# A change to a kernel

A Trainium2 kernel in raw Bass. Each change is traced through the code before it is run; then its result is given, and at the end why.

## The inputs

The reference program's inputs, by name, type and shape:

~~~text
x: float32 [625, 256]
src: int32 [20000]
dst: int32 [20000]
L0_gnn_attn_l: float32 [256]
L0_gnn_attn_r: float32 [256]
L0_gnn_fe_W1: float32 [512, 4]
L0_gnn_fe_b1: float32 [4]
L0_gnn_fe_g1: float32 [4]
L0_gnn_fe_be1: float32 [4]
L0_gnn_fe_m1: float32 [4]
L0_gnn_fe_v1: float32 [4]
L0_gnn_fe_W2: float32 [4, 256]
L0_gnn_fe_b2: float32 [256]
L0_gnn_fe_g2: float32 [256]
L0_gnn_fe_be2: float32 [256]
L0_gnn_fe_m2: float32 [256]
L0_gnn_fe_v2: float32 [256]
L0_gnn_fn_W1: float32 [512, 4]
L0_gnn_fn_b1: float32 [4]
L0_gnn_fn_g1: float32 [4]
L0_gnn_fn_be1: float32 [4]
L0_gnn_fn_m1: float32 [4]
L0_gnn_fn_v1: float32 [4]
L0_gnn_fn_W2: float32 [4, 256]
L0_gnn_fn_b2: float32 [256]
L0_gnn_fn_g2: float32 [256]
L0_gnn_fn_be2: float32 [256]
L0_gnn_fn_m2: float32 [256]
L0_gnn_fn_v2: float32 [256]
L0_ffn_router_w: float32 [32, 256]
L0_ffn_router_b: float32 [32]
L0_ffn_W1: float32 [32, 256, 64]
L0_ffn_b1: float32 [32, 64]
L0_ffn_W2: float32 [32, 64, 256]
L0_ffn_b2: float32 [32, 256]
L1_gnn_W: float32 [3, 256, 256]
L1_gnn_b: float32 [3, 256]
L1_ffn_W_gat: float32 [256, 16]
L1_ffn_att_src: float32 [4, 4]
L1_ffn_att_dst: float32 [4, 4]
L1_ffn_b_gat: float32 [16]
L1_ffn_ln_gamma: float32 [16]
L1_ffn_ln_beta: float32 [16]
L1_ffn_W1: float32 [4, 256, 512]
L1_ffn_b1: float32 [4, 512]
L1_ffn_W2: float32 [4, 512, 256]
L1_ffn_b2: float32 [4, 256]
L1_ffn_edge_index: int32 [2, 32768]
L2_gnn_W_heads: float32 [8, 64, 256]
L2_gnn_b_heads: float32 [8, 64]
L2_gnn_a_heads: float32 [8, 128]
L2_gnn_g_heads: float32 [8, 64]
L2_gnn_beta_heads: float32 [8, 64]
L2_gnn_W_out: float32 [256, 512]
L2_gnn_b_out: float32 [256]
L2_gnn_a_out: float32 [512]
L2_gnn_g_out: float32 [256]
L2_gnn_beta_out: float32 [256]
L2_ffn_Wg: float32 [256, 8]
L2_ffn_bg: float32 [8]
L2_ffn_bias: float32 [8]
L2_ffn_W1: float32 [8, 256, 512]
L2_ffn_b1: float32 [8, 512]
L2_ffn_W2: float32 [8, 512, 256]
L2_ffn_b2: float32 [8, 256]
L3_gnn_W_conv: float32 [256, 128]
L3_gnn_b_conv: float32 [128]
L3_gnn_W_lin: float32 [128, 256]
L3_gnn_b_lin: float32 [256]
L3_ffn_attention_mask: float32 [8, 1, 1, 128]
L3_ffn_wr: float32 [256, 1]
L3_ffn_br: float32 [1]
L3_ffn_w1: float32 [256, 1024]
L3_ffn_b1: float32 [1024]
L3_ffn_w2: float32 [1024, 256]
L3_ffn_b2: float32 [256]
~~~

## The kernel

This version passes the check below. Parts that the changes do not touch are left out, as marked.

~~~python
import numpy as np
N, P, J, D = 625, 125, 5, 256
E1, E2 = 20000, 32768
NT1, NT2 = E1 // 125, E2 // 128
FFN_TILES = [16, 16, 32, 8]
FFN_BASE = [0, 16, 32, 64]
FFN_EXPERTS = [32, 4, 8, 1]
ROW_SIZES = [("b", 520), ("g", 520), ("be", 520), ("m", 520), ("v", 520),
             ("router_b", 32), ("gcn_b2", 256),
             ("att_src", 16), ("att_dst", 16), ("b_gat", 16), ("ln_gamma", 16), ("ln_beta", 16),
             ("b_heads", 512), ("a_src", 512), ("a_dst", 512), ("g_heads", 512), ("beta_heads", 512),
             ("b_out", 256), ("a_out_src", 256), ("a_out_dst", 256), ("g_out", 256), ("beta_out", 256),
# ... lines 13 to 18 left out
W_SIZES = [("table", 14), ("fn_W1b", 4), ("router", 32), ("W_gat", 16), ("Wg", 8), ("wr", 1), ("W_conv", 128),
           ("W_heads", 512), ("gcn_W", 768)]
# ... lines 21 to 40 left out
def gnn_ffn_program(nc, a, out):
# ... lines 42 to 47 left out
    AX = mybir.AxisListType.X
# ... lines 49 to 52 left out
    with ctx:
        def sb(name, shape, dt=F32):
            return ctx.enter_context(nc.sbuf_tensor(name, shape, dt))
# ... lines 56 to 58 left out
        node_id = sb("node_id", [128, J])
        before8 = sb("before8", [P, 8, 8])
        before4 = sb("before4", [P, 4, 4])
        rev32 = sb("rev32", [P, 32])
        ones_row = sb("ones_row", [1, N])
        ones_col = sb("ones_col", [128, 1])
# ... lines 65 to 71 stand in the diff
        b2 = sb("b2", [32, 4, D])
        id1 = sb("id1", [P, 2, NT1])
        id2 = sb("id2", [128, 2, TOP])
        is_usual = sb("is_usual", [1, 3], I32)
        usual = sb("usual", [128, 3])
        zero16 = sb("zero16", [128, 128], BF16)
        X = sb("X", [P, J, D])
        XN = sb("XN", [P, J, D])
        XT = sb("XT", [128, 2, N])
        TT = sb("TT", [P, J, D])
# ... lines 82 to 90 left out
        big = sb("big", [128, 4, J * N])
        bounds = big[0:P, 2, 400:720].rearrange("p (a b) -> p a b", a=2)
        inside = big[0:P, 2, 720:880]
        inside2 = big[0:P, 2, 2000:2160]
        bounds2 = big[:, 2, 2200:2200 + 2 * TOP].rearrange("p (a b) -> p a b", a=2)
        key = big[:, 3, 0:NT2]
        top = big[:, 3, 300:300 + TOP]
        rest2 = big[:, 3, 500:500 + 2 * NT2].rearrange("p (a b) -> p a b", a=2)
        scr2 = big[:, 3, 1100:1100 + 2 * NT2].rearrange("p (a b) -> p a b", a=2)
# ... lines 100 to 102 left out
        HA = C2[:, :, :].rearrange("p j n -> p (j n)")[:, 0:J * 512].rearrange("p (j n) -> p j n", j=J)
        HB_ = C2T[:, :, :].rearrange("p j n -> p (j n)")[:, 0:J * 512].rearrange("p (j n) -> p j n", j=J)
# ... lines 105 to 108 left out
        idxrow = big[0:P, 1, 0:2000].bitcast(I32).rearrange("p (b c) -> p b c", b=2)
        idxrow16 = big[0:P, 1, 2000:3000].bitcast(F16).rearrange("p (b c) -> p b c", b=2)
        onehotT = big[0:P, 2:4, :].rearrange("p a c -> p (a c)")[:, 0:5000].bitcast(BF16).rearrange(
# ... lines 112 to 114 left out
        gT = big[0:30, 2:4, :].rearrange("p a c -> p (a c)")[:, 5000:6000].rearrange("p (b c) -> p b c", b=2)
# ... lines 116 to 121 left out
        in_TT = TT[:, :, :].rearrange("p j n -> p (j n)")
        foldS, foldT = in_TT[:, 0:520], in_TT[:, 520:1040]
        idx1 = big[0:P, 2, 0:2 * NT1].bitcast(I32).rearrange("p (a b) -> p a b", a=2)
        idx2 = big[:, 2, 1000:1000 + 2 * NT2].bitcast(I32).rearrange("p (a b) -> p a b", a=2)
        w2v = big[0:32, 0, 0:514].rearrange("p (a b) -> p a b", a=2)
        w2r = big[0:32, 0, 514:1028].rearrange("p (a b) -> p a b", a=2)
        w2h = big[0:32, 0, 1028:1285].bitcast(BF16).rearrange("p (a b) -> p a b", a=2)
        w2m = big[0:32, 0, 1285:1542].bitcast(BF16).rearrange("p (a b) -> p a b", a=2)
        w2s = sb("w2s", [32, 2, 257], BF16)
        hT = sb("hT", [32, 2, 500], BF16)
        EF = big[:, 2:4, :].rearrange("p a c -> p (a c)")[:, 0:2000].rearrange("p (b h c) -> p b h c", b=2, h=2)
        msg = big[0:P, 0, 0:4 * 257].rearrange("p (b c) -> p b c", b=4)
        msgr = big[0:P, 0, 1100:1100 + 4 * 257].rearrange("p (b c) -> p b c", b=4)
        msg16 = big[0:P, 1, 0:1548].bitcast(BF16).rearrange("p (b s c) -> p b s c", b=4, s=3)[:, :, :, 0:257]
# ... lines 136 to 139 left out
        grow16 = big[:, 0:2, :].rearrange("p a c -> p (a c)")[:, 0:5000].bitcast(BF16).rearrange(
            "p (e n) -> p e n", e=16)
        grow = big[:, 0:2, :].rearrange("p a c -> p (a c)")[:, 0:5000].rearrange("p (e n) -> p e n", e=8)
        gateT16 = big[0:32, 2, 0:313].bitcast(BF16)[:, 0:N]
        pair16 = big[0:32, 2, 320:1344].bitcast(BF16).rearrange("p (e c) -> p e c", e=16)
# ... lines 145 to 154 left out
        asrc = sb("asrc", [P, J, 8])
        adst = sb("adst", [P, J, 8])
# ... lines 157 to 161 left out
        wrow = big[0:P, 3, 0:N]
        PS = ctx.enter_context(nc.psum_tensor("PS", [128, 8, 512], F32))
# ... lines 164 to 166 left out
        def yv(j):
            return PS[0:P, 4 + j // 2, (j % 2) * 256:(j % 2) * 256 + 256]
        def blocks(ap):
            return ap.rearrange("p (b c) -> p b c", c=125)
        def row(name, p=P):
            o, s = ROW_AT[name]
            return rows[0:p, o:o + s]
        def wm(name, h):
            o, s = W_AT[name]
            return wmat[:, h, o:o + s]
        def mid_b(ap, n):
            return ap.unsqueeze(1).to_broadcast([ap.shape[0], n, ap.shape[1]])
        def last_b(ap, n):
            return ap.unsqueeze(2).to_broadcast([ap.shape[0], ap.shape[1], n])
        names = """consts usual_ready usual_psum usual_known rest_onehot rest_used x_in idx_in l0_in rest_in out_done
# ... lines 182 to 186 left out
            logit_in edge_exp h1_ready
            hT_psum hT_sb fe_psum ef_act ef_dve fn1_psum fn1_read h2_ready
            hT2_psum hT2_sb fn2_psum msg_ready msg_hi msg_rest msg_mid msg_lo msg_used edges_done
            deg_ready deg_std b_ready bt_psum bt_act bt_dve
            t_ready t_act t_dve agg_psum h_act h_dve last_psum
# ... lines 192 to 198 stand in the diff
        S = {n: ctx.enter_context(nc.semaphore(n)) for n in names}
        idx_row_in = [ctx.enter_context(nc.semaphore(f"idx_row_in{u}")) for u in range(2)]
        w_in = [ctx.enter_context(nc.semaphore(f"w_in{u}")) for u in range(4)]
        def chunk_loops(eng, body, usual_order):
            if not usual_order:
                body(0, lambda u: range(J))
                body(1, lambda u: range(J))
                with eng.Fori(2, 20) as i:
                    body(i, lambda u: range(J))
                return
            for m in range(J):
# ... lines 210 to 214 left out
                else:
                    body(4 * m, at(4 * m))
                    with eng.Fori(4 * m + 1, 4 * m + 3) as i:
# ... lines 218 to 222 left out
        def _(sp):
            sp.dma_start(X[:], a["x"].rearrange("(j p) d -> p j d", p=P)).then_inc(S["x_in"], 16)
            sp.dma_start(idx2, a["idx2"]).then_inc(S["idx_in"], 16)
            sp.dma_start(idx1, a["idx1"]).then_inc(S["idx_in"], 16)
            sp.dma_start(bounds, a["bounds"].rearrange("a b -> (a b)").unsqueeze(0).to_broadcast([P, 2 * NT1])
                         .rearrange("p (a b) -> p a b", a=2)).then_inc(S["idx_in"], 16)
            sp.dma_start(bounds2, a["bounds2"].rearrange("a b -> (a b)").unsqueeze(0).to_broadcast([128, 2 * TOP])
                         .rearrange("p (a b) -> p a b", a=2)).then_inc(S["idx_in"], 16)
            sp.dma_start(wmat[:], a["wmat"]).then_inc(S["l0_in"], 16)
            sp.dma_start(w2rows[:], a["w2rows"]).then_inc(S["l0_in"], 16)
# ... lines 233 to 239 stand in the diff
                sp.dma_start(wtile[:, u, :], a["wffn"][u]).then_inc(w_in[u], 16)
            def id_rows(i, first):
                for u in range(2):
                    if not first:
                        sp.wait_ge(S["rows_cast"], 2 * i + u - 1)
                    sp.dma_start(idxrow[:, u, :], a["idxrow"][ds(2 * i + u, 1), :].to_broadcast([P, 1000])
                                 ).then_inc(idx_row_in[u], 16)
            sp.wait_ge(S["edge_max_ready"], 1)
            id_rows(0, True)
            with sp.Fori(1, 20) as i:
                id_rows(i, False)
            with sp.Fori(1, {2: 4, 3: 4, 4: 8, 5: 8, 6: 16, 7: 16, 8: 18}.get(STOP, 2)) as i:
                for u in range(4 if STOP > 1 else 0):
                    sp.wait_ge(S["y_used"], 4 * i + u - 3)
                    sp.dma_start(wtile[:, u, :], a["wffn"][ds(4 * i + u, 1), :, :].rearrange("a p c -> p (a c)")
                                 ).then_inc(w_in[u], 16)
            sp.wait_ge(S["x_final"], 1)
            sp.dma_start(out.rearrange("(j p) d -> p j d", p=P), X[:]).then_inc(S["out_done"], 16)
            sp.wait_ge(S["out_done"], 16)
        @block.gpsimd
        def _(pool):
            g = nc.gpsimd
            step = [0]
            def link(ins):
                step[0] += 1
                ins.then_inc(S["pool_step"], 1)
                pool.wait_ge(S["pool_step"], step[0])
# ... lines 267 to 310 left out
            with pool.Fori(0, 19) as i:
# ... lines 312 to 315 left out
            tri = big[0:P, 0, :]
# ... lines 317 to 325 left out
        def _(act):
            s = nc.scalar
            def layernorm(k):
# ... lines 329 to 331 left out
                s.copy(blocks(XT[:, 0, :]), wide(0)).then_inc(S["xt_sb"], 1)
# ... lines 333 to 364 left out
            with act.Fori(2, 19) as i:
# ... lines 366 to 369 left out
            s.activation(EX, EX, ACT.Exp).then_inc(S["edge_exp"], 1)
# ... lines 371 to 378 left out
            def loop_a(i, last):
                for u in range(2):
                    if not (last and u == 1):
                        edge_hT(2 * i + u + 1, 1 - u)
                    edge_relu(2 * i + u, u)
            loop_a(0, False)
            with act.Fori(1, 19) as i:
                loop_a(i, False)
            loop_a(19, True)
# ... lines 388 to 407 left out
            with act.Fori(1, 19) as i:
# ... lines 409 to 412 left out
            def gate_rows(n, done):
                tiles = 16 if n == 0 else FFN_EXPERTS[n]
                dst = grow16 if n == 0 else grow
                for e in range(0, tiles, 2):
                    act.wait_ge(S["gr_psum"], done + e + 1)
                    s.copy(blocks(dst[:, e, :]), wide(0)).then_inc(S["gr_act"], 1)
            def hidden(n, func):
# ... lines 420 to 429 left out
                with act.Fori(1, T // 4) as i:
                    body(i, False)
            act.wait_ge(S["rest_in"], 64)
# ... lines 433 to 447 left out
            for l in range(3):
                act.wait_ge(S["t_ready"], l + 1)
                s.copy(TT[:, 0:2, :], tps[:, 0:512].rearrange("p (j c) -> p j c", c=D)).then_inc(S["t_act"], 1)
                if l < 2:
                    act.wait_ge(S["agg_psum"], 2 * l + 1)
                    s.activation(blocks(XT[:, 0, :]), wide(0), ACT.Relu,
# ... lines 454 to 457 left out
            def z(b):
                return big[0:P, b, :].rearrange("p (j n) -> p j n", j=J)
            def scores(h):
                act.wait_ge(S["rows2_psum"], 2 * h + 1)
                for j in range(J):
                    ins = s.activation(blocks(z(h)[:, j, :]), wide(0, P), ACT.Relu,
                                       bias=asrc[:, j, h:h + 1])
                ins.then_inc(S["gat_sum"], 1)
            def exps(h):
                act.wait_ge(S["gat_sub"], h + 1)
                for j in range(J):
                    ins = s.activation(z(h)[:, j, :], z(h)[:, j, :], ACT.Exp, bias=pa02[:, j, h:h + 1])
                ins.then_inc(S["gat_exp"], 1)
            scores(0)
            for h in range(4):
                if h < 3:
                    scores(h + 1)
# ... lines 475 to 478 left out
            s.activation(s32a[:, :, 0:4], s32a[:, :, 0:4], ACT.Exp).then_inc(S["sm_out"], 1)
# ... lines 480 to 484 left out
            act.wait_ge(S["s_ready"], 1)
            s.activation(esrc[:], asrc[:], ACT.Exp, scale=-0.2).then_inc(S["esrc_ready"], 1)
            def head_relu(h):
                act.wait_ge(S["head_row"], h + 1)
                if h >= 4:
                    act.wait_ge(S["head_psum"], h - 3)
                for j in range(J):
                    ins = s.activation(blocks(z(h % 4)[:, j, :]), wide(2 * (h % 2), P), ACT.Relu,
                                       bias=adst[:, j, h:h + 1])
                ins.then_inc(S["relu_act"], 1)
            def head_exp(h):
                act.wait_ge(S["relu_dve" if h % 2 else "relu_act"], h // 2 + 1)
                for j in range(J):
                    ins = s.activation(z(h % 4)[:, j, :], z(h % 4)[:, j, :], ACT.Exp, scale=-0.8,
                                       bias=nb02[:, j, h:h + 1])
                ins.then_inc(S["head_exp"], 1)
            head_relu(0)
            for h in range(8):
                if h % 2 and h < 7:
                    head_relu(h + 1)
                head_exp(h)
# ... lines 506 to 512 stand in the diff
                s.copy(blocks(x2t[:, k, :]), wide(0)).then_inc(S["x2_act"], 1)
            act.wait_ge(S["so_ready"], 1)
            s.activation(esrc[:, :, 0], asrc[:, :, 0], ACT.Exp, scale=-0.2).then_inc(S["esrc_ready"], 1)
            act.wait_ge(S["o_row"], 1)
            for j in range(J):
                ins = s.activation(blocks(z(0)[:, j, :]), wide(0, P), ACT.Relu, bias=adst[:, j, 0:1])
            ins.then_inc(S["relu_act"], 1)
            act.wait_ge(S["relu_act"], 5)
            for j in range(J):
                ins = s.activation(z(0)[:, j, :], z(0)[:, j, :], ACT.Exp, scale=-0.8, bias=nb02[:, j, 0:1])
            ins.then_inc(S["o_exp"], 1)
            act.wait_ge(S["hln_var"], 2)
            s.activation(std[:], veps[:], ACT.Sqrt).then_inc(S["hln_std"], 1)
            act.wait_ge(S["oelu_in"], 1)
            s.activation(XN[:], XN[:], ACT.Exp).then_inc(S["oelu_exp"], 1)
            if STOP <= 5:
                return
            layernorm(5)
            act.wait_ge(S["sm_in"], 2)
            s.activation(s32a[:, :, 0:8], s32a[:, :, 0:8], ACT.Exp).then_inc(S["sm_out"], 1)
            gate_rows(2, 20)
            hidden(2, ACT.Relu)
            if STOP <= 6:
                return
            layernorm(6)
            act.wait_ge(S["t_ready"], 4)
            s.copy(TT[:, :, 0:128], PS[0:P, 4:6, :].rearrange("p b c -> p (b c)")[:, 0:640].rearrange(
                "p (j c) -> p j c", c=128)).then_inc(S["t_act"], 1)
            act.wait_ge(S["agg_psum"], 5)
            s.activation(blocks(XT[:, 0, :]), wide(0), ACT.Identity, bias=cols[:, COL_CONV:COL_CONV + 1]
# ... lines 543 to 550 left out
        def _(pe):
            mm = nc.tensor.matmul
            idn = ident[0:P, 0:P]
            def layernorm(k):
                pe.wait_ge(S["ln_rows"], J * (k + 1))
                for h in range(2):
                    for j in range(J):
                        ins = nc.tensor.transpose(wide(2 * h)[:, j, :], XN[:, j, h * 128:h * 128 + 128], idn)
                    ins.then_inc(S["xt_psum"], 1)
                pe.wait_ge(S["xt_sb"], 2 * (k + 1))
            def project(name, outs, done):
                for j in range(J):
                    for h in range(2):
                        ins = mm(outs[j], XT[:, h, j * P:j * P + P], wm(name, h), start=(h == 0), stop=(h == 1))
                ins.then_inc(done, 1)
            def spread(b, col, p, done):
                for j in range(J):
                    ins = mm(wide(b, p)[:, j, :], col(j), idn, start=True, stop=True)
# ... lines 569 to 572 left out
            project("table", [PS[0:P, 4, 16 * j:16 * j + 14] for j in range(J)], S["table_ready"])
            def clear(banks):
                for b in banks:
                    mm(PS[0:P, b, 0:500], zero16[:, 0:P], zero16[:, 0:1].to_broadcast([128, 500]), start=True,
                       stop=False, skip_group_check=True)
            def count(t, u, rows_, nodes, ready="onehot_ready", used="onehot_used"):
                pe.wait_ge(S[ready], t + 1)
                for m in nodes:
                    w = onehot[0:rows_, u, 1, m * P:m * P + P]
                    mm(PS[0:P, m, 0:500], w, onehot[0:rows_, u, 0, 0:500], start=False, stop=False,
                       skip_group_check=True)
                    b, c = (5, m * P) if m < 4 else (6, 0)
                    ins = mm(PS[0:P, b, c:c + P], w, onehot[0:rows_, u, 0, 500:625], start=False, stop=False,
# ... lines 586 to 588 left out
            mm(PS[0:1, 7, 0:3], ones_col[:], usual[:], start=True, stop=True).then_inc(S["usual_psum"], 1)
# ... lines 590 to 594 left out
            with pe.If(none_left < 1):
                with pe.Fori(0, NT2 // 4) as i:
                    for u in range(4):
                        count(4 * i + u, u, 128, range(J), "rest_onehot", "rest_used")
            with pe.If(even2 > 0):
                for r in range(0, TOP, 8):
                    with pe.Fori(r // 4, r // 4 + 2) as i:
                        for u in range(4):
                            count(4 * i + u, u, 128, usual_node_tiles2(r))
            with pe.Else():
                with pe.Fori(0, TOP // 4) as i:
# ... lines 606 to 609 left out
            with pe.If(flag > 0):
                for m in range(J):
# ... lines 612 to 614 left out
                    with pe.Fori(t0 // 4 + 1, t0 // 4 + TILES_PER_NODE_TILE // 4 - 1) as i:
# ... lines 616 to 620 left out
            with pe.Else():
                with pe.Fori(0, NT1 // 4) as i:
# ... lines 623 to 627 left out
            def gather(i, nodes):
                for u in range(2):
# ... lines 630 to 634 left out
                    for n, (sd, j) in enumerate(sides):
                        ins = mm(PS[0:30, u, 0:500], tab16[:, sd, j, :, :].rearrange("p a b -> p (a b)"),
# ... lines 637 to 640 left out
            def turn(t, u):
# ... lines 642 to 644 left out
                mm(PS[0:P, 2 + u, 0:30], gT[:, u, 0:P], ident[0:30, 0:30], start=True, stop=True)
# ... lines 646 to 655 left out
            def edge_transpose(t, u, first):
                if not first:
                    pe.wait_ge(S["hT_sb"], t - 1)
                for q in range(4):
                    ins = mm(hTp[u][:, q, :], hs16[:, ds(4 * t + q, 1), :].rearrange("p a c -> p (a c)"),
                             ident16[0:P, 0:P], start=True, stop=True)
                ins.then_inc(S["hT_psum"], 1)
            def edge_up(t, u, first):
# ... lines 664 to 667 left out
                for h in range(2):
                    ins = mm(PS[:, 2 + 2 * u + h, 0:500], w2s[:, 0, h * 128:h * 128 + 128], hT[:, u, :],
# ... lines 670 to 683 left out
            def loop_a(i, first, last):
                for u in range(2):
                    t = 2 * i + u
                    if not (last and u == 1):
                        edge_transpose(t + 1, 1 - u, first and u == 0)
                    edge_up(t, u, first)
                    if not (first and u == 0):
                        edge_down(t - 1, 1 - u, first)
# ... lines 692 to 753 left out
            def gate_rows(n, done):
# ... lines 755 to 761 left out
                for e in range(16 if n == 0 else E):
                    if e >= 2:
                        pe.wait_ge(S["gr_dve" if e % 2 else "gr_act"], done // 2 + e // 2)
                    if n == 0:
                        for c0, c1 in ((0, 4), (4, 5)):
                            ins = mm(wide(2 * (e % 2))[:, c0:c1, :], pair16[:, e, :], gateT16[:, c0 * P:c1 * P],
# ... lines 768 to 775 left out
            def ffn(n):
                base, T, E = FFN_BASE[n], FFN_TILES[n], FFN_EXPERTS[n]
                def up(i, u, first):
# ... lines 779 to 782 left out
                    for c0, c1 in ((0, 4), (4, 5)):
                        for h in range(2):
                            ins = mm(wide(2 * (u % 2))[:, c0:c1, :], wtile[:, u, h * 128:h * 128 + 128],
                                     XT[:, h, c0 * P:c1 * P], start=(h == 0), stop=(h == 1))
                    ins.then_inc(S["h_psum"], 1)
                src, ready = (hidg, S["h_gated"]) if n < 3 else (hid, S["h_sb"])
                def down(i, u, first):
                    t = base + 4 * i + u
                    pe.wait_ge(ready, t + 1)
                    for j in range(J):
                        ins = mm(yv(j), src[:, u % 2, j * P:j * P + P], wtile[:, u, 256:512],
                                 start=first and j % 2 == 0, stop=False, skip_group_check=True)
                    ins.then_inc(S["y_used"], 1)
                def body(i, first, last):
                    for u in range(4):
                        if u < 3:
                            up(i, u + 1, first and u == 0)
                        elif not last:
# ... lines 801 to 804 left out
                if T > 8:
                    with pe.Fori(1, T // 4 - 1) as i:
# ... lines 807 to 809 left out
                for j in range(J):
                    ins = mm(yv(j), lhs[0:E, j * P:j * P + P], b2[0:E, n, :], start=False, stop=True,
                             skip_group_check=True)
                ins.then_inc(S["y_ready"], 1)
            pe.wait_ge(S["rest_in"], 64)
            small = [PS[0:P, 7, 32 * j:32 * j + 32] for j in range(J)]
            layernorm(1)
            project("router", small, S["logits_ready"])
# ... lines 818 to 822 left out
            b1 = big[0:P, 2, :].rearrange("p (j n) -> p j n", j=J)
            for i in range(10):
                src = b1 if i < 5 else C2
                if i >= 2:
                    pe.wait_ge(S["bt_dve" if i % 2 else "bt_act"], i // 2)
                for j in range(J):
                    ins = nc.tensor.transpose(wide(2 * (i % 2), P)[:, j, :], src[:, j, (i % 5) * P:(i % 5) * P + P], idn)
# ... lines 830 to 833 left out
            def aggregate(h, width, done):
                for c0, c1 in ((0, 4), (4, 5)):
                    for i in range(J):
                        ins = mm(wide(2 * h)[:, c0:c1, :], TT[:, i, h * 128:h * 128 + 128], AH[:, i, c0 * P:c1 * P],
                                 start=(i == 0), stop=(i == J - 1))
                ins.then_inc(done, 1)
            for l in range(3):
# ... lines 841 to 843 left out
                for j in range(J):
                    for h in range(2):
                        o = W_AT["gcn_W"][0] + l * D
                        ins = mm(yv(j), XT[:, h, j * P:j * P + P], wmat[:, h, o:o + D], start=(h == 0), stop=(h == 1))
# ... lines 848 to 853 left out
                else:
                    for j in range(J):
                        for i in range(J):
                            ins = mm(yv(j), AH[:, i, j * P:j * P + P], TT[:, i, :], start=(i == 0), stop=(i == J - 1))
# ... lines 858 to 860 left out
            def z(b):
                return big[0:P, b, :].rearrange("p (j n) -> p j n", j=J)
            layernorm(3)
            project("W_gat", [v[:, 0:16] for v in small], S["gat_h"])
            pe.wait_ge(S["gat_a"], 1)
            for h in range(4):
                if h >= 2:
                    pe.wait_ge(S["row_read"], h - 1)
                spread(2 * (h % 2), lambda j: asrc[:, j, h:h + 1].to_broadcast([P, P]), P, S["row_psum"])
            pe.wait_ge(S["gat_a"], 2)
            def two_rows(h):
                if h:
                    pe.wait_ge(S["gat_sum"], h)
                spread(0, lambda j: adst[:, j, h:h + 1].to_broadcast([P, P]), P, S["rows2_psum"])
# ... lines 875 to 878 left out
            for h in range(4):
# ... lines 880 to 882 left out
                for i in range(J):
                    for j in range(J):
                        ins = mm(PS[0:P, 7, (i * 4 + h) * 5:(i * 4 + h) * 5 + 5], z(h)[:, j, i * P:i * P + P],
                                 hx[:, j, h, :], start=(j == 0), stop=(j == J - 1))
                ins.then_inc(S["gat_mm"], 1)
            gate_rows(1, 16)
            ffn(1)
# ... lines 890 to 902 stand in the diff
                    head_row(h + 2)
                pe.wait_ge(S["head_mul"], h + 1)
                if h >= 2:
                    pe.wait_ge(S["head_out"], h - 1)
                for i in range(J):
                    for j in range(J):
                        ins = mm(PS[0:P, 4 + h % 2, i * 64:i * 64 + 64], z(h % 4)[:, j, i * P:i * P + P],
                                 HA[:, j, h * 64:h * 64 + 64], start=(j == 0), stop=(j == J - 1))
                ins.then_inc(S["head_psum"], 1)
            pe.wait_ge(S["x2_ready"], 1)
            x2t = big[:, 3, 0:2500].rearrange("p (k n) -> p k n", k=4)
            for k in range(4):
                if k >= 2:
                    pe.wait_ge(S["x2_dve" if k % 2 else "x2_act"], k // 2)
                for j in range(J):
                    ins = nc.tensor.transpose(wide(2 * (k % 2))[:, j, :], HB_[:, j, k * 128:k * 128 + 128], idn)
                ins.then_inc(S["x2_psum"], 1)
            pe.wait_ge(S["x2_act"], 2)
# ... lines 921 to 927 stand in the diff
            pe.wait_ge(S["o_mul"], 1)
            for i in range(J):
                for j in range(J):
                    ins = mm(yv(i), z(0)[:, j, i * P:i * P + P], TT[:, j, :], start=(j == 0), stop=(j == J - 1))
            ins.then_inc(S["o_psum"], 1)
# ... lines 933 to 935 left out
            project("Wg", [v[:, 0:8] for v in small], S["logits_ready"])
# ... lines 937 to 942 left out
            project("W_conv", [tps[:, 128 * j:128 * j + 128] for j in range(J)], S["t_ready"])
# ... lines 944 to 946 left out
            for j in range(J):
                ins = mm(yv(j), XT[:, 0, j * P:j * P + P], wlin[:], start=True, stop=True)
# ... lines 949 to 952 left out
            project("wr", [PS[0:P, 7, j:j + 1] for j in range(J)], S["logits_ready"])
# ... lines 954 to 960 left out
        def _(dve):
            v = nc.vector
            step = [0]
            def link(ins):
                step[0] += 1
                ins.then_inc(S["vector_step"], 1)
                dve.wait_ge(S["vector_step"], step[0])
# ... lines 968 to 972 left out
            def moments(src):
                for j in range(J):
                    ins = v.bn_stats(stats[:, j, :], src(j))
# ... lines 976 to 979 left out
            def layernorm(k):
# ... lines 981 to 984 left out
                for j in range(J):
                    ins = v.tensor_scalar(XN[:, j, :], X[:, j, :], mv[:, j, 0:1], rstd[:, j:j + 1], ALU.subtract,
# ... lines 987 to 989 left out
                v.tensor_copy(blocks(XT[:, 1, :]), wide(2)).then_inc(S["xt_sb"], 1)
# ... lines 991 to 994 left out
            v.tensor_scalar_add(foldS, row("v"), EPS).then_inc(S["fold_var"], 1)
            dve.wait_ge(S["fold_std"], 1)
            link(v.reciprocal(foldS, foldS))
            link(v.tensor_tensor(foldS, foldS, row("g"), ALU.mult))
            link(v.tensor_tensor(foldT, row("b"), row("m"), ALU.subtract))
            link(v.tensor_tensor(foldT, foldT, foldS, ALU.mult))
            link(v.tensor_tensor(foldT, foldT, row("be"), ALU.add))
            for n, o in ((0, 4), (1, 264)):
                link(v.tensor_tensor(w2v[:, n, 0:D], w2rows[:, n, :], foldS[0:32, o:o + D], ALU.mult))
                link(v.scalar_tensor_tensor(out=w2v[:, n, 0:D], in0=foldT[0:32, o:o + D], scalar=part[:, 3:4],
                                            in1=w2v[:, n, 0:D], op0=ALU.mult, op1=ALU.add))
                link(v.tensor_copy(w2v[:, n, D:D + 1], part[:, 3:4]))
# ... lines 1007 to 1022 left out
            link(v.tensor_reduce(usual[0:P, 0:1], inside, AX, ALU.min))
# ... lines 1024 to 1042 left out
            link(v.tensor_reduce(usual[:, 1:2], key, AX, ALU.max))
# ... lines 1044 to 1050 left out
            v.tensor_reduce(usual[:, 2:3], s_ge, AX, ALU.min).then_inc(S["usual_ready"], 1)
# ... lines 1052 to 1062 left out
            with dve.If(none_left < 1):
# ... lines 1064 to 1072 left out
                with dve.Fori(1, NT2 // 4) as i:
# ... lines 1074 to 1077 left out
            with dve.Fori(1, TOP // 4) as i:
                for u in range(4):
                    onehots(id2, 4 * i + u, u, 128, (0, 1), 4 * i + u - 3)
            with dve.Fori(0, NT1 // 4) as i:
                for u in range(4):
                    onehots(id1, 4 * i + u, u, P, (0, 1), 4 * i + u + TOP - 3)
            def z(b):
                return big[0:P, b, :].rearrange("p (j n) -> p j n", j=J)
# ... lines 1086 to 1088 left out
            def masked_max(dst, mask, scratch, scores):
                for j in range(J):
                    ins = v.tensor_tensor_reduce(out=blocks(scratch[:, j, :]), in0=blocks(mask[:, j, :]), in1=scores,
                                                 scale=1.0, scalar=-3e38, op0=ALU.add, op1=ALU.max, accum_out=dst[j])
# ... lines 1093 to 1103 left out
            def add_parts(t, u):
                dve.wait_ge(S["gT_psum"], t + 1)
                v.tensor_reduce(GS[:, ds(4 * t, 4), :], PS[0:P, 2 + u, 0:120].rearrange(
                    "p (q a b) -> p q a b", q=4, b=3), AX, ALU.add).then_inc(S["gather_read"], 1)
# ... lines 1108 to 1131 left out
            def stack(h, pre, o):
                link(v.tensor_tensor(h, pre, mid_b(foldS[0:P, o:o + 4], NT1), ALU.mult))
                link(v.tensor_tensor(h, h, mid_b(foldT[0:P, o:o + 4], NT1), ALU.add))
# ... lines 1135 to 1147 left out
            def edge_add(t, u):
                dve.wait_ge(S["fn1_psum"], t + 1)
                v.tensor_tensor(FR[:, ds(4 * t, 4), :], PS[0:P, 6 + u, 0:16].rearrange("p (q c) -> p q c", q=4),
                                GS[:, ds(4 * t, 4), 5:9], ALU.add).then_inc(S["fn1_read"], 1)
            def loop_a(i, first):
                for u in range(2):
# ... lines 1154 to 1161 stand in the diff
            stack(h2, FR, 260).then_inc(S["h2_ready"], 1)
            dve.wait_ge(S["edge_exp"], 1)
            def message(i, q, first):
                t = 8 * i + q
                onehots(id1, t, q % 4, P, (1,), None if first and q < 4 else TOP + NT1)
# ... lines 1167 to 1177 left out
            with dve.Fori(1, 20) as i:
# ... lines 1179 to 1183 left out
            for j in range(J):
                ins = v.scalar_tensor_tensor(out=XN[:, j, :], in0=PS[0:P, j, 0:D], scalar=s5a[:, j:j + 1],
                                             in1=XN[:, j, :], op0=ALU.mult, op1=ALU.add)
            link(ins)
            link(v.tensor_tensor(X[:], X[:], XN[:], ALU.add))
# ... lines 1189 to 1191 left out
            def gate_rows(n, done):
# ... lines 1193 to 1195 left out
                dst = grow16 if n == 0 else grow
# ... lines 1197 to 1201 left out
                for e in range(1, tiles, 2):
                    dve.wait_ge(S["gr_psum"], done + e + 1)
                    v.tensor_copy(blocks(dst[:, e, :]), wide(2)).then_inc(S["gr_dve"], 1)
                dve.wait_ge(S["gr_dve"], (done + tiles) // 2)
                dve.wait_ge(S["gr_act"], (done + tiles) // 2)
            def gating(n):
# ... lines 1208 to 1218 left out
                with dve.Fori(1, T // 4) as i:
                    body(i, False)
                dve.wait_ge(S["y_ready"], n + 1)
            def add_y():
                for j in range(J):
                    ins = v.tensor_tensor(X[:, j, :], X[:, j, :], yv(j), ALU.add)
                link(ins)
            def top_two(E, before, k):
# ... lines 1227 to 1236 left out
                link(v.tensor_reduce(rank, s3, AX, ALU.add))
                link(v.tensor_reduce(s5a[:], sc, AX, ALU.max))
# ... lines 1239 to 1243 left out
                link(v.tensor_reduce(s5a[:], sc, AX, ALU.add))
# ... lines 1245 to 1249 left out
            link(v.tensor_tensor(s32a[:], small, mid_b(row("router_b"), J), ALU.add))
            link(v.tensor_reduce(s5a[:], s32a[:], AX, ALU.max))
            link(v.tensor_tensor(s32b[:], s32a[:], last_b(s5a[:], 32), ALU.is_equal))
            link(v.tensor_tensor(s32b[:], s32b[:], mid_b(rev32[:], J), ALU.mult))
            link(v.tensor_reduce(s5a[:], s32b[:], AX, ALU.max))
# ... lines 1255 to 1257 left out
            for j in range(J):
                ins = v.scalar_tensor_tensor(out=X[:, j, :], in0=yv(j), scalar=0.0, in1=X[:, j, :], op0=ALU.max,
# ... lines 1260 to 1264 left out
            link(v.tensor_reduce(dinv[:], C1[:], AX, ALU.add))
# ... lines 1266 to 1286 left out
            for l in range(3):
                dve.wait_ge(S["t_ready"], l + 1)
                v.tensor_copy(TT[:, 2:5, :], tps[:, 512:1280].rearrange("p (j c) -> p j c", c=D)
                              ).then_inc(S["t_dve"], 1)
                if l < 2:
                    dve.wait_ge(S["agg_psum"], 2 * l + 2)
                    v.tensor_scalar(blocks(XT[:, 1, :]), wide(2), cols[:, COL_GCN + 2 * l + 1:COL_GCN + 2 * l + 2],
                                    0.0, ALU.add, ALU.max).then_inc(S["h_dve"], 1)
            dve.wait_ge(S["last_psum"], 1)
            for j in range(J):
                ins = v.tensor_tensor(XN[:, j, :], yv(j), row("gcn_b2"), ALU.add)
            link(ins)
            link(v.scalar_tensor_tensor(out=X[:], in0=XN[:], scalar=0.0, in1=X[:], op0=ALU.max, op1=ALU.add))
# ... lines 1300 to 1305 left out
            for name, dst in (("att_src", asrc), ("att_dst", adst)):
                link(v.tensor_tensor(s32a[:, :, 0:16], small[:, :, 0:16], mid_b(row(name), J), ALU.mult))
                link(v.tensor_reduce(dst[:, :, 0:4], s32a[:, :, 0:16].rearrange("p j (h e) -> p j h e", h=4), AX,
# ... lines 1309 to 1316 left out
            link(v.tensor_tensor(mx[:], mx[:], adst[:, :, 0:4], ALU.add))
            link(v.scalar_tensor_tensor(out=mx[:], in0=mx[:], scalar=0.2, in1=mx[:], op0=ALU.mult, op1=ALU.max))
            link(v.tensor_scalar(pa02[:], asrc[:, :, 0:4], 0.2, None, ALU.mult))
            v.scalar_tensor_tensor(out=bmax[:], in0=adst[:, :, 0:4], scalar=0.2, in1=mx[:], op0=ALU.mult,
# ... lines 1321 to 1345 left out
            link(v.tensor_tensor(g16, g16, mid_b(row("b_gat"), J), ALU.add))
# ... lines 1347 to 1354 left out
            link(v.tensor_tensor(g16, g16, mid_b(row("ln_gamma"), J), ALU.mult))
            link(v.tensor_tensor(g16, g16, mid_b(row("ln_beta"), J), ALU.add))
            link(v.tensor_reduce(s32a[:, :, 0:4], g16.rearrange("p j (h e) -> p j e h", h=4), AX, ALU.add))
            link(v.tensor_scalar(s32a[:, :, 0:4], s32a[:, :, 0:4], 0.25, None, ALU.mult))
            top_two(4, before4, 1)
            gate_rows(1, 16)
            gating(1)
            add_y()
            if STOP <= 4:
# ... lines 1364 to 1378 stand in the diff
                v.tensor_tensor(HB_[:, :, h * 64:h * 64 + 64], PS[0:P, 4 + h % 2, 0:320].rearrange(
                    "p (i c) -> p i c", c=64), last_b(esrc[:, :, h], 64), ALU.mult).then_inc(S["head_out"], 1)
            def head_relu(h):
                dve.wait_ge(S["head_row"], h + 1)
                if h >= 4:
                    dve.wait_ge(S["head_psum"], h - 3)
                for j in range(J):
                    ins = v.tensor_scalar(blocks(z(h % 4)[:, j, :]), wide(2, P), adst[:, j, h:h + 1], 0.0, ALU.add,
                                          ALU.max)
                ins.then_inc(S["relu_dve"], 1)
            for h in range(8):
                if h % 2 == 0:
                    head_relu(h + 1)
                dve.wait_ge(S["head_exp"], h + 1)
                v.tensor_tensor(z(h % 4), z(h % 4), C1[:], ALU.mult).then_inc(S["head_mul"], 1)
                if h >= 1:
                    head_out(h - 1)
            head_out(7)
            dve.wait_ge(S["head_out"], 8)
            hp = HB_.rearrange("p j (h e) -> p (j h) e", h=8)
            hq = HA.rearrange("p j (h e) -> p (j h) e", h=8)
            link(v.tensor_reduce(s40a[:], hp, AX, ALU.add))
            link(v.tensor_scalar(s40a[:], s40a[:], 1.0 / 64, None, ALU.mult))
            link(v.tensor_tensor(hp, hp, last_b(s40a[:], 64), ALU.subtract))
            link(v.tensor_tensor(hq, hp, hp, ALU.mult))
            link(v.tensor_reduce(s40a[:], hq, AX, ALU.add))
            v.tensor_scalar(s40a[:], s40a[:], 1.0 / 64, EPS, ALU.mult, ALU.add).then_inc(S["hln_var"], 1)
            dve.wait_ge(S["hln_std"], 1)
# ... lines 1407 to 1431 stand in the diff
            dve.wait_ge(S["esrc_ready"], 2)
            for j in range(J):
                ins = v.tensor_scalar(TT[:, j, :], yv(j), esrc[:, j, 0:1], None, ALU.mult)
            link(ins)
            moments(lambda j: TT[:, j, :])
            v.tensor_scalar_add(veps[:], mv[:, :, 1], EPS).then_inc(S["hln_var"], 1)
            dve.wait_ge(S["hln_std"], 2)
            link(v.reciprocal(rstd[:], std[:]))
            for j in range(J):
                ins = v.tensor_scalar(TT[:, j, :], TT[:, j, :], mv[:, j, 0:1], rstd[:, j:j + 1], ALU.subtract, ALU.mult)
# ... lines 1442 to 1451 stand in the diff
                return
            layernorm(5)
            dve.wait_ge(S["logits_ready"], 2)
            link(v.tensor_tensor(s32a[:, :, 0:8], small[:, :, 0:8], mid_b(row("bg"), J), ALU.add))
            link(v.tensor_tensor(s32a[:, :, 0:8], s32a[:, :, 0:8], mid_b(row("bias"), J), ALU.add))
# ... lines 1457 to 1466 left out
            link(v.tensor_tensor(X[:], X[:], mid_b(row("b_lin"), J), ALU.add))
# ... lines 1468 to 1472 left out
            v.tensor_scalar(s5a[:], PS[0:P, 7, 0:5], row("br"), None, ALU.add).then_inc(S["w_col"], 1)
# ... lines 1474 to 1481 left out
            link(v.tensor_reduce(s5b[:], z(1), AX, ALU.add))
            link(v.tensor_scalar(s5b[:], s5b[:], int(0.5 * N) - 1 - 0.5, None, ALU.is_lt))
            link(v.tensor_tensor(s5b[:], s5b[:], s5a[:], ALU.mult))
            link(v.tensor_tensor(X[:], X[:], XN[:], ALU.add))
            dve.wait_ge(S["y_ready"], 4)
            for j in range(J):
                ins = v.scalar_tensor_tensor(out=X[:, j, :], in0=yv(j), scalar=s5b[:, j:j + 1], in1=X[:, j, :],
                                             op0=ALU.mult, op1=ALU.add)
            ins.then_inc(S["x_final"], 1)
def kernel(**inputs):
# ... lines 1492 to 1495 left out
    w1 = np.concatenate([i["L0_ffn_W1"].transpose(1, 0, 2).reshape(D, -1), i["L1_ffn_W1"].transpose(1, 0, 2).reshape(D, -1),
                         i["L2_ffn_W1"].transpose(1, 0, 2).reshape(D, -1), i["L3_ffn_w1"]], axis=1)
    w2 = np.concatenate([i["L0_ffn_W2"].reshape(-1, D), i["L1_ffn_W2"].reshape(-1, D), i["L2_ffn_W2"].reshape(-1, D),
# ... lines 1499 to 1503 left out
    table = np.concatenate([fe1[:D], i["L0_gnn_attn_l"][:, None], fn1[:D], fe1[D:], i["L0_gnn_attn_r"][:, None]], axis=1)
    wmat = np.concatenate([table, fn1[D:], i["L0_ffn_router_w"].T, i["L1_ffn_W_gat"], i["L2_ffn_Wg"], i["L3_ffn_wr"],
                           i["L3_gnn_W_conv"], i["L2_gnn_W_heads"].reshape(512, D).T,
                           i["L1_gnn_W"].transpose(1, 0, 2).reshape(D, 768)], axis=1)
# ... lines 1508 to 1515 left out
    for n in ("b_heads", "g_heads", "beta_heads", "b_out", "g_out", "beta_out"):
        f[n] = i["L2_gnn_" + n].reshape(-1)
    f["a_src"], f["a_dst"] = i["L2_gnn_a_heads"][:, :64].reshape(-1), i["L2_gnn_a_heads"][:, 64:].reshape(-1)
    f["a_out_src"], f["a_out_dst"] = i["L2_gnn_a_out"][:D], i["L2_gnn_a_out"][D:]
# ... lines 1520 to 1523 left out
    w2rows = np.zeros((32, 2, D), np.float32)
# ... lines 1525 to 1531 left out
    b2 = np.zeros((32, 4, D), np.float32)
    for n, k in enumerate(("L0_ffn_b2", "L1_ffn_b2", "L2_ffn_b2", "L3_ffn_b2")):
        v = i[k].reshape(-1, D)
        b2[:v.shape[0], n] = v
    sd = np.stack([i["src"], i["dst"]])
# ... lines 1537 to 1543 left out
    arrays = {"x": i["x"], "bounds2": bounds2, "bounds": bounds, "idx1": idx1, "idx2": idx2, "idxrow": idxrow, "wmat": wmat, "w2rows": w2rows, "part": part,
              "rows": rows, "cols": cols, "wout": i["L2_gnn_W_out"].T, "wlin": i["L3_gnn_W_lin"], "b2": b2, "wffn": wffn}
# ... lines 1546 to 1551 left out
    out = nc.dram_tensor("out_x", (N, D), _mybir.dt.float32, kind="ExternalOutput").ap()
# ... lines 1553 to 1555 left out
~~~

## The check

Each version is built for the chip and then run in the instruction-level simulator with its race detector on. The run must end, and the outputs must be finite and agree with the reference within bounds. A version can fail by a data race, a semaphore race, a deadlock, NaN or inf, wrong values, a read of memory that it has not written, or a refusal by the build. The simulator fills memory that was never written with NaN and refuses most reads of bytes that still belong to an earlier tile.

## Change 1, to the kernel above

~~~diff
--- before.py
+++ after.py
@@ -65,7 +65,9 @@
         rows = sb("rows", [128, ROWS])
         cols = sb("cols", [128, COLS])
         wmat = sb("wmat", [128, 2, WCOLS])
-        wout = sb("wout", [128, 4, D])
+        wout = sb("wout", [128, 4, D + 2])
+        wscore = sb("wscore", [128, 2, 16])
+        sbias = sb("sbias", [P, 18])
         wlin = sb("wlin", [128, D])
         w2rows = sb("w2rows", [32, 2, D])
         part = sb("part", [32, 4])
@@ -192,7 +194,7 @@
             gat_h gat_a row_psum row_read rows2_psum gat_sum gat_sub gat_exp gat_mul gat_mm
             gat_var gat_std sm_in sm_out gates_ready gr_psum gr_act gr_dve gt_psum gt_sb
             h_psum h_sb h_gated y_used y_ready logits_ready
-            hh_psum s_ready head_row esrc_ready relu_act relu_dve head_exp head_mul head_psum head_out head_read
+            hh_psum hh_read s_psum s_ready head_row esrc_ready relu_act relu_dve head_exp head_mul head_psum head_out head_read
             hln_var hln_std elu_in elu_exp x2_ready x2_psum x2_act x2_dve
             ho_psum so_ready o_row o_exp o_mul o_psum oelu_in oelu_exp
             w_col w_row_psum w_row_sb w_bcast x_final tri_ready""".split()
@@ -233,7 +235,7 @@
             sp.dma_start(part[:], a["part"]).then_inc(S["l0_in"], 16)
             sp.dma_start(rows[:], a["rows"].to_broadcast([128, ROWS])).then_inc(S["l0_in"], 16)
             sp.dma_start(cols[:], a["cols"]).then_inc(S["rest_in"], 16)
-            sp.dma_start(wout[:], a["wout"].rearrange("(k p) n -> p k n", p=128)).then_inc(S["rest_in"], 16)
+            sp.dma_start(wout[:, :, 0:D], a["wout"].rearrange("(k p) n -> p k n", p=128)).then_inc(S["rest_in"], 16)
             sp.dma_start(wlin[:], a["wlin"]).then_inc(S["rest_in"], 16)
             sp.dma_start(b2[:], a["b2"]).then_inc(S["rest_in"], 16)
             for u in range(4):
@@ -506,7 +508,7 @@
             act.wait_ge(S["hln_var"], 1)
             s.activation(s40a[:], s40a[:], ACT.Sqrt).then_inc(S["hln_std"], 1)
             act.wait_ge(S["elu_in"], 1)
-            s.activation(HA, HA, ACT.Exp).then_inc(S["elu_exp"], 1)
+            s.activation(HA, HB_, ACT.Exp).then_inc(S["elu_exp"], 1)
             x2t = big[:, 3, 0:2500].rearrange("p (k n) -> p k n", k=4)
             for k in range(0, 4, 2):
                 act.wait_ge(S["x2_psum"], k + 1)
@@ -890,13 +892,25 @@
             if STOP <= 4:
                 return
             layernorm(4)
-            project("W_heads", [PS[0:P, 3 + j, :] for j in range(J)], S["hh_psum"])
-            pe.wait_ge(S["s_ready"], 1)
+            for j in range(J):
+                for h in range(2):
+                    ins = mm(PS[0:P, 2, 16 * j:16 * j + 16], XT[:, h, j * P:j * P + P], wscore[:, h, :],
+                             start=(h == 0), stop=(h == 1))
+            ins.then_inc(S["s_psum"], 1)
+            def project_heads(j):
+                for h in range(2):
+                    ins = mm(PS[0:P, 3 + j, :], XT[:, h, j * P:j * P + P], wm("W_heads", h), start=(h == 0), stop=(h == 1))
+                ins.then_inc(S["hh_psum"], 1)
             def head_row(h):
                 if h >= 2:
                     pe.wait_ge(S["relu_dve" if h % 2 else "relu_act"], h // 2)
                 spread(2 * (h % 2), lambda j: asrc[:, j, h:h + 1].to_broadcast([P, P]), P, S["head_row"])
+            project_heads(0)
+            pe.wait_ge(S["s_ready"], 1)
             head_row(0)
+            for j in range(1, J):
+                project_heads(j)
+            pe.wait_ge(S["hh_read"], 1)
             head_row(1)
             for h in range(8):
                 if h < 6:
@@ -921,7 +935,8 @@
             pe.wait_ge(S["x2_dve"], 2)
             for j in range(J):
                 for k in range(4):
-                    ins = mm(yv(j), x2t[:, k, j * P:j * P + P], wout[:, k, :], start=(k == 0), stop=(k == 3))
+                    ins = mm(PS[0:P, 3 + j, 0:D + 2], x2t[:, k, j * P:j * P + P], wout[:, k, :], start=(k == 0),
+                             stop=(k == 3))
             ins.then_inc(S["ho_psum"], 1)
             pe.wait_ge(S["so_ready"], 1)
             spread(0, lambda j: asrc[:, j, 0:1].to_broadcast([P, P]), P, S["o_row"])
@@ -1154,8 +1169,33 @@
                     edge_relu(2 * i + u, u)
                     if not (first and u == 0):
                         edge_add(2 * i + u - 1, 1 - u)
+            def score_weights(n):
+                src = n % 2 == 0
+                tmp = big[:, 1, 0:1024].rearrange("p (k c) -> p k c", k=4)
+                if n < 4:
+                    a_row, w, out = row("a_src" if src else "a_dst", 128), wm("W_heads", n // 2), \
+                        wscore[:, n // 2, 8 * (n % 2):8 * (n % 2) + 8]
+                    link(v.tensor_tensor(big[:, 1, 0:512], w, a_row, ALU.mult))
+                    link(v.tensor_reduce(out, big[:, 1, 0:512].rearrange("p (h e) -> p h e", h=8), AX, ALU.add))
+                elif n < 6:
+                    a_row = row("a_out_src" if src else "a_out_dst", 128)
+                    link(v.tensor_tensor(tmp, wout[:, :, 0:D], mid_b(a_row, 4), ALU.mult))
+                    link(v.tensor_reduce(wout[:, :, D + n % 2], tmp, AX, ALU.add))
+                elif n < 8:
+                    link(v.tensor_tensor(big[0:P, 1, 0:512], row("b_heads"), row("a_src" if src else "a_dst"), ALU.mult))
+                    link(v.tensor_reduce(sbias[:, 8 * (n % 2):8 * (n % 2) + 8],
+                                         big[0:P, 1, 0:512].rearrange("p (h e) -> p h e", h=8), AX, ALU.add))
+                else:
+                    link(v.tensor_tensor(big[0:P, 1, 0:D], row("b_out"), row("a_out_src" if src else "a_out_dst"),
+                                         ALU.mult))
+                    link(v.tensor_reduce(sbias[:, 16 + n % 2:17 + n % 2], big[0:P, 1, 0:D], AX, ALU.add))
+            dve.wait_ge(S["rest_in"], 64)
             loop_a(0, True)
-            with dve.Fori(1, 20) as i:
+            for m in range(1, 6):
+                score_weights(2 * m - 2)
+                loop_a(m, False)
+                score_weights(2 * m - 1)
+            with dve.Fori(6, 20) as i:
                 loop_a(i, False)
             edge_add(39, 1)
             dve.wait_ge(S["fn1_read"], 40)
@@ -1364,15 +1404,14 @@
                 v.tensor_copy(s5b[:], s5a[:]).then_inc(S["x_final"], 1)
                 return
             layernorm(4)
-            dve.wait_ge(S["hh_psum"], 1)
-            for j in range(J):
-                ins = v.tensor_tensor(HA[:, j, :], PS[0:P, 3 + j, :], row("b_heads"), ALU.add)
-            link(ins)
-            tmp = z(2).rearrange("p j n -> p (j n)")[:, 0:J * 512].rearrange("p (j n) -> p j n", j=J)
-            for name, dst in (("a_src", asrc), ("a_dst", adst)):
-                link(v.tensor_tensor(tmp, HA, mid_b(row(name), J), ALU.mult))
-                link(v.tensor_reduce(dst[:], tmp.rearrange("p j (h e) -> p j h e", h=8), AX, ALU.add))
+            dve.wait_ge(S["s_psum"], 1)
+            scores = PS[0:P, 2, 0:16 * J].rearrange("p (j c) -> p j c", c=16)
+            v.tensor_tensor(asrc[:], scores[:, :, 0:8], mid_b(sbias[:, 0:8], J), ALU.add)
+            link(v.tensor_tensor(adst[:], scores[:, :, 8:16], mid_b(sbias[:, 8:16], J), ALU.add))
             v.tensor_scalar(nb02[:], adst[:], -0.2, None, ALU.mult).then_inc(S["s_ready"], 1)
+            for j in range(J):
+                dve.wait_ge(S["hh_psum"], j + 1)
+                v.tensor_tensor(HA[:, j, :], PS[0:P, 3 + j, :], row("b_heads"), ALU.add).then_inc(S["hh_read"], 1)
             dve.wait_ge(S["esrc_ready"], 1)
             def head_out(h):
                 dve.wait_ge(S["head_psum"], h + 1)
@@ -1407,25 +1446,23 @@
             link(v.reciprocal(s40a[:], s40a[:]))
             link(v.tensor_tensor(hp, hp, last_b(s40a[:], 64), ALU.mult))
             link(v.tensor_tensor(HB_, HB_, mid_b(row("g_heads"), J), ALU.mult))
-            link(v.tensor_tensor(HB_, HB_, mid_b(row("beta_heads"), J), ALU.add))
-            v.tensor_scalar(HA, HB_, 0.0, None, ALU.min).then_inc(S["elu_in"], 1)
+            v.tensor_tensor(HB_, HB_, mid_b(row("beta_heads"), J), ALU.add).then_inc(S["elu_in"], 1)
             dve.wait_ge(S["elu_in"], 1)
+            elu = z(2).rearrange("p j n -> p (j n)")[:, 0:J * 512].rearrange("p (j n) -> p j n", j=J)
+            link(v.tensor_scalar(elu, HB_, 0.0, -1.0, ALU.max, ALU.add))
             dve.wait_ge(S["elu_exp"], 1)
-            link(v.tensor_scalar(HA, HA, -1.0, None, ALU.add))
-            v.scalar_tensor_tensor(out=HB_, in0=HB_, scalar=0.0, in1=HA, op0=ALU.max, op1=ALU.add
+            v.scalar_tensor_tensor(out=HB_, in0=HA, scalar=1.0, in1=elu, op0=ALU.min, op1=ALU.add
                                    ).then_inc(S["x2_ready"], 1)
             x2t = big[:, 3, 0:2500].rearrange("p (k n) -> p k n", k=4)
             for k in range(1, 4, 2):
                 dve.wait_ge(S["x2_psum"], k + 1)
                 v.tensor_copy(blocks(x2t[:, k, :]), wide(2)).then_inc(S["x2_dve"], 1)
             dve.wait_ge(S["ho_psum"], 1)
-            for j in range(J):
-                ins = v.tensor_tensor(TT[:, j, :], yv(j), row("b_out"), ALU.add)
-            link(ins)
-            for name, dst in (("a_out_src", asrc), ("a_out_dst", adst)):
-                link(v.tensor_tensor(XN[:], TT[:], mid_b(row(name), J), ALU.mult))
-                link(v.tensor_reduce(dst[:, :, 0], XN[:], AX, ALU.add))
+            v.tensor_scalar(asrc[:, :, 0], PS[0:P, 3:3 + J, D], sbias[:, 16:17], None, ALU.add)
+            link(v.tensor_scalar(adst[:, :, 0], PS[0:P, 3:3 + J, D + 1], sbias[:, 17:18], None, ALU.add))
             v.tensor_scalar(nb02[:, :, 0], adst[:, :, 0], -0.2, None, ALU.mult).then_inc(S["so_ready"], 1)
+            for j in range(J):
+                v.tensor_tensor(TT[:, j, :], PS[0:P, 3 + j, 0:D], row("b_out"), ALU.add)
             dve.wait_ge(S["o_exp"], 1)
             v.tensor_tensor(z(0), z(0), C1[:], ALU.mult).then_inc(S["o_mul"], 1)
             dve.wait_ge(S["o_psum"], 1)
@@ -1442,10 +1479,9 @@
             link(ins)
             link(v.tensor_tensor(TT[:], TT[:], mid_b(row("g_out"), J), ALU.mult))
             link(v.tensor_tensor(TT[:], TT[:], mid_b(row("beta_out"), J), ALU.add))
-            v.tensor_scalar(XN[:], TT[:], 0.0, None, ALU.min).then_inc(S["oelu_in"], 1)
+            link(v.tensor_scalar(TT[:], TT[:], 0.0, -1.0, ALU.max, ALU.add))
             dve.wait_ge(S["oelu_exp"], 1)
-            link(v.tensor_scalar(XN[:], XN[:], -1.0, None, ALU.add))
-            link(v.scalar_tensor_tensor(out=XN[:], in0=TT[:], scalar=0.0, in1=XN[:], op0=ALU.max, op1=ALU.add))
+            link(v.scalar_tensor_tensor(out=XN[:], in0=XN[:], scalar=1.0, in1=TT[:], op0=ALU.min, op1=ALU.add))
             link(v.tensor_tensor(X[:], X[:], XN[:], ALU.add))
             if STOP <= 5:
                 v.tensor_copy(s5b[:], s5a[:]).then_inc(S["x_final"], 1)
~~~

### Trace

1. Hunks in order.
 - SBUF: `wout` goes from 256 to 258 columns; `wscore [128,2,16]` and `sbias [P,18]` are new.
 - Semaphore names: `hh_read` and `s_psum` are added.
 - SP: the `wout` load targets columns 0:D, still +16 on `rest_in`.
 - ACT: the heads' exponential reads `HB_` and writes `HA`.
 - PE: scores go to bank 2 (`s_psum`), `project_heads(j)` goes to bank 3+j (`hh_psum` once per j), and `head_row(0)` and `head_row(1)` are interleaved with them.
 - PE: the output projection writes 258 columns into banks 3..7.
 - DVE: `score_weights(0..9)` sit around `loop_a(1..5)`, with scratch in `big[:, 1, 0:1024]`.
 - DVE: scores are read from bank 2, and `HA` is filled per j with `hh_read`.
 - DVE: the heads' ELU uses `elu` in z(2); output scores are read from columns 256 and 257.
 - DVE: the output ELU is rewritten around `TT`, `XN`, `oelu_in` and `oelu_exp`.

2. New operands before first read. `for m in range(1, 6)` calls n = 0,1 up to 8,9, so all ten run. n=0..3 fill `wscore[:, 0, 0:8]`, `[0, 8:16]`, `[1, 0:8]`, `[1, 8:16]`: all 32 columns. n=4,5 fill wout columns 256 and 257 for four k. n=6,7 fill `sbias` 0:16 and n=8,9 fill columns 16 and 17. Each product is followed by `link`, so each reduce sees it. `dve.wait_ge(S["rest_in"], 64)` covers four loads of 16, wout among them. The `rows` and `wmat` loads count on `l0_in`; `rows` is already used on this queue in the fold. Every byte has a writer.

3. Are the loop trips preserved? Trip 0, then 1..5 in Python, then `dve.Fori(6, 20)` for 6..19: twenty trips, as before. The closing `edge_add(39, 1)` is unchanged. `link` counts static steps outside the Fori, so `vector_step` stays consistent.

4. Does the scratch in `big[:, 1, 0:1024]` hit live data? `idxrow` lies at 0:2000 there, filled by SP for the gather. The gather's reductions feed `GS` and the softmax stack, and those precede `loop_a` on DVE. `msg16` (0:1548) is built by messages after `edge_exp`. The EF view is in slices 2 and 3, and `w2v` and its relatives are in slice 0. The lines between the gather and this loop are left out, so another user of slice 1 cannot be excluded there; no printed line shows one at work between them.

5. Bank 2 for scores. PE writes `PS[0:P, 2, 16*j:16*j+16]`, up to column 80. The previous contents, `wide(2)` of layernorm 4, are copied by DVE before `xt_sb` reaches the value PE awaits. DVE reads scores after `s_psum` 1. Does the next PE write to bank 2 overlap that read? It is `head_row(1)`, behind `hh_read` 1. The first `hh_read` increment follows the score reads on DVE, with `link` and `s_ready` between. Bank 3 is covered by the same wait, since j=0 is the tile read first.

6. Banks 4..7. `project_heads(1..4)` write banks 4..7 and DVE reads bank 3+j only after `hh_psum` j+1. The first head product into bank 4 waits `head_mul` 1; that DVE instruction comes after all five HA additions and a wait on `esrc_ready`. The Trainium skill's PSUM page says VectorE queues are strict FIFO. `head_row(0)` uses banks 0 and 1 only, and needs `s_ready`, which needs `s_psum`, issued earlier. There is no cycle here.

7. Heads' ELU. DVE increments `elu_in` on the beta addition and waits for it; ACT then reads `HB_` and writes `HA`, while DVE writes `elu` in z(2) and only reads `HB_`. `HB_` is overwritten after `elu_exp`. z(2) was last read by PE for head 6; `head_out` waits `head_psum` 7, so that is finished. Value: min(exp(x),1) + max(x,0) − 1 equals ELU for either sign. This closes.

8. Output projection. Matmuls of 258 fp32 columns fit a 512-column bank. Bank 3 was last used by the odd x2 transposes, and `pe.wait_ge(S["x2_dve"], 2)` stands before. DVE reads columns 256 and 257 with stride one bank. The TT additions come before `o_mul` on the queue, and PE reads `TT` and overwrites yv banks 4..6 after `o_mul`. Ordered.

9. Output ELU, the last hunk. Before the change, `v.tensor_scalar(XN[:], TT[:], 0.0, None, ALU.min).then_inc(S["oelu_in"], 1)` started the exchange. That line is removed. In its place stands `link(v.tensor_scalar(TT[:], TT[:], 0.0, -1.0, ALU.max, ALU.add))`, whose increment goes to `vector_step`. Does the preceding beta line carry the signal, as the heads' version does? It reads `link(v.tensor_tensor(TT[:], TT[:], mid_b(row("beta_out"), J), ALU.add))`, an unchanged line with no `oelu_in`.

10. Did the ACT side drop its wait? The ACT code around it is outside every hunk and still reads `act.wait_ge(S["oelu_in"], 1)` and then `s.activation(XN[:], XN[:], ACT.Exp).then_inc(S["oelu_exp"], 1)`. No other printed line increments `oelu_in`, and the old producer was that one removed line. So the value stays 0 against a wait for 1. DVE then sits at `dve.wait_ge(S["oelu_exp"], 1)`, whose only increment is the activation behind the stuck wait. PE waits for layernorm 5 rows and SP for `x_final`. None can move.

11. A second fault lies behind the first: nothing between layernorm 4 and that activation writes the `TT` value into `XN`, so the exponential would act on old normalised rows and give finite wrong numbers. It is never reached, because the wait holds.

12. Ranking. The missing `oelu_in` increment is certain on every schedule. The wrong `XN` input comes only after it. The scratch overlap of step 4 is only a possibility resting on unprinted lines. The earlier new accesses closed. Forecast: ACT and DVE wait on each other for ever in the output attention's ELU.

Verdict before the run: it deadlocks (chance of passing: 3 in 100).

### Result

The version deadlocked.

~~~text
DeadlockException: Deadlock detected!
simulate(): machine quiescent with 69 timeline(s) still parked — deadlock:
  core 0 I-267: parked on SemWait { wait: SyncWait { sync_type: semaphore, id: 191, ant_name: Some("y_ready"), wait_mode: sem_ge_imm, wait_value: Some(3), wait_reg: None }, receive_overhead_ns: 35 }
  core 0 I-6469: parked on SemWait { wait: SyncWait { sync_type: semaphore, id: 115, ant_name: Some("ln_rows"), wait_mode: sem_ge_imm, wait_value: Some(30), wait_reg: None }, receive_overhead_ns: 29 }
~~~

## Trying a fix

Steps 9 to 11 found it: `oelu_in` has no increment. The cut message shows two of 69 waits: PE's `ln_rows` at 30 (layernorm 5) and `y_ready` at 3, both downstream. A repair must signal from the beta addition, exponentiate `TT`, and delay the in-place maximum until `oelu_exp`.

~~~diff
--- before.py
+++ after.py
@@ -527,5 +527,5 @@
             s.activation(std[:], veps[:], ACT.Sqrt).then_inc(S["hln_std"], 1)
             act.wait_ge(S["oelu_in"], 1)
-            s.activation(XN[:], XN[:], ACT.Exp).then_inc(S["oelu_exp"], 1)
+            s.activation(XN[:], TT[:], ACT.Exp).then_inc(S["oelu_exp"], 1)
             if STOP <= 5:
                 return
@@ -1479,7 +1479,7 @@
             link(ins)
             link(v.tensor_tensor(TT[:], TT[:], mid_b(row("g_out"), J), ALU.mult))
-            link(v.tensor_tensor(TT[:], TT[:], mid_b(row("beta_out"), J), ALU.add))
+            v.tensor_tensor(TT[:], TT[:], mid_b(row("beta_out"), J), ALU.add).then_inc(S["oelu_in"], 1)
+            dve.wait_ge(S["oelu_exp"], 1)
             link(v.tensor_scalar(TT[:], TT[:], 0.0, -1.0, ALU.max, ALU.add))
-            dve.wait_ge(S["oelu_exp"], 1)
             link(v.scalar_tensor_tensor(out=XN[:], in0=XN[:], scalar=1.0, in1=TT[:], op0=ALU.min, op1=ALU.add))
             link(v.tensor_tensor(X[:], X[:], XN[:], ALU.add))
~~~

The beta addition now raises `oelu_in` to 1, so ACT reads finished `TT` values and writes `XN`. DVE overwrites `TT` only after `oelu_exp`, which closes the new read-before-write hazard, and the sum min(exp(x),1) + max(x,0) − 1 is the ELU. No space or count is added. What remains is a race or wrong value that the deadlock hid, for example step 4's scratch overlap on unprinted lines; passing is likely. Chance of passing: 88 in 100.

The patched version passed the check.

The run confirms that the patched version ends without a race and agrees with the reference; it was not run on a chip. The patch cures both faults, though none of its three edits was tested alone. It gives up one overlap of the change: the maximum on `TT` now waits for `oelu_exp`. That order is needed while it writes in place and ACT reads `TT`; a separate buffer would keep the overlap, as `elu` in the heads' ELU does. The "must" before the patch is too strict: putting back the removed minimum into `XN`, with its `oelu_in` increment, would also supply both the signal and the operand; that was not run.

## Why change 1 failed

The rule, from the code: a `wait_ge` for 1 or more on a semaphore that stands at 0 is met only if some instruction increments that semaphore. Before the change the minimum both wrote `XN` and carried the signal, and `TT` stayed untouched until after the exponential.

A chip would be harmed too: the code leaves a wait that cannot be satisfied, which the Trainium skill's page on debugging hangs lists as a cause of kernel hangs. Not run on a chip.

The trace in hindsight. Steps 9 and 10 decided it, by the true cause. Step 4, "The EF view is in slices 2 and 3": a slice holds 5·625 = 3125 columns, so 0:2000 lies wholly in slice 2. Step 10, "SP for `x_final`": the first two FFNs give 16 + 16 = 32 `y_used` increments, and SP's weight loop (full run) waits for 33 at 4·9 + 0 − 3, before it reaches `x_final`.

The scratch doubt in step 4 rested on left-out lines; the pass of the patched version, which keeps that scratch, settles it for the simulator.

To carry over. When an edit folds away or relinks an instruction that carried a cross-engine increment and a wait for it remains, find the new carrier of that increment and check that the waiting engine's operand is the buffer that now holds its input.
